# A change to a kernel

A Trainium2 kernel in raw Bass. Each change is traced through the code before it is run; then its result is given, and at the end why.

## The inputs

From the reference program:

~~~python
kernel_name = 'mk_decoder_postln_d1_seqx_r8_eb2bc0'
~~~

The reference program's inputs, by name, type and shape:

~~~text
x: float32 [2, 256, 512]
ctx_4096: float32 [2, 512, 512]
L0_attn_w_attn: float32 [512, 1536]
L0_attn_b_attn: float32 [1536]
L0_attn_w_proj: float32 [512, 512]
L0_attn_b_proj: float32 [512]
L0_xattn_Wq: float32 [512, 4096]
L0_xattn_Wk: float32 [512, 1024]
L0_xattn_Wv: float32 [512, 1024]
L0_xattn_Wo: float32 [4096, 512]
L0_xattn_q_norm_w: float32 [128]
L0_xattn_k_norm_w: float32 [128]
L0_ffn_up: float32 [16, 32, 128]
L0_ffn_down: float32 [16, 128, 32]
L0_ffn_perm: int32 [512]
~~~

## The kernel

This version passes the check below. Parts that the changes do not touch are left out, as marked.

~~~python
from contextlib import ExitStack
import concourse.bass as bass
from concourse import mybir
P = 128
ALU = mybir.AluOpType
ACT = mybir.ActivationFunctionType
AX = mybir.AxisListType
F32 = mybir.dt.float32
F32R = mybir.dt.float32r
I32 = mybir.dt.int32
B, S, D = 2, 256, 512
TOK = B * S
TT = TOK // P
KT = D // P
# ... lines 15 to 34 left out
def f32(ap):
    return ap.bitcast(F32)
# ... lines 37 to 168 left out
            order += [("QM", (1, 1)), ("WL", 2), ("WL", 3)]
        order.append(("XM", j))
        if j > 0:
            order.append(("XI", j - 1))
        order.append(("XE", j))
    parts(1)
    order.append(("XI", UT - 1))
    parts(max(0, ROWS * PARTS - q))
    parts(4)
    order += [("XS", UT), ("XS", UT + 1)]
    parts(1)
    assert q == ROWS * PARTS + 5
    return order
def self_attention_and_keys(nc, d, k):
    with ExitStack() as ctx:
        t = Tensors(nc, ctx)
        xT_hi, xT_lo = k.x1_hi, k.x1_lo
        w_raw = k.wq_raw
        w_hi = t.sb("w_hi", [P, 4, KT, D], F32R)
        w_lo = t.sb("w_lo", [P, 4, KT, D], F32R)
# ... lines 189 to 194 stand in the diff
        cols = t.sb("cols", [P, NCOLS])
        nw = t.sb("nw", [P, 1])
        even = t.sb("even", [P, 1])
        odd = t.sb("odd", [P, 1])
        even_bias = t.sb("even_bias", [P, KT])
        minus_half = k.minus_half
        c_raw, rel = k.k_raw0[:, 0:D], k.k_raw0[:, D:D + S]
        proj_bias = pT[:, 0, 0:2, :].rearrange("p i t -> p (i t)")[:, 0:D]
        nm = t.sb("nm_self", [P, 2, QUAD, 2])
        rsum = t.sb("rsum_self", [P, 2, QUAD, 2])
        rinv = t.sb("rinv_self", [P, 2, QUAD, 2])
        stats = t.sb("stats1", [P, TT, 6])
        mv = t.sb("mv1", [P, TT, 2])
        var = t.sb("var1", [P, TT])
        rstd = t.sb("rstd1", [P, TT])
        k_rows = t.sb("k_rows", [P, KVH, HD])
        k_sq = t.sb("k_sq", [P, KVH // 2, HD])
        k_ss = t.sb("k_ss", [P, KVH])
        k_ms = t.sb("k_ms", [P, KVH])
        k_inv = t.sb("k_inv", [P, KVH])
        kT_st = t.sb("kT_st", [P, KVH, P])
        v_st = t.sb("v_st", [P, KVH, HD])
        x, bank, ident = k.x, k.bank, k.ident
        bias_in, proj_bias_in = t.sem("bias_in"), t.sem("proj_bias_in")
        x_in = [t.sem(f"x_in{j}") for j in range(TT)]
        w_in = [t.sem(f"w_in{i}") for i in range(KT)]
        const, mask, zeros = t.sem("const_ready"), t.sem("mask_ready"), t.sem("zeros_ready")
        xt_ps, xt_hi, xt_lo = t.sem("xt_ps"), t.sem("xt_hi"), t.sem("xt_lo")
        w_his, w_los, late_los = t.sem("w_his"), t.sem("w_los"), t.sem("late_los")
# ... lines 224 to 249 left out
        before = {4: ("K", 0), 7: ("K", 3), 5: ("K", 1), 6: ("K", 2)}
        place, quad, rows_over = {("CT", 0): (1, None)}, 0, {}
        ring_uses = 0
        for what, a in ORDER:
            if what == "S":
                quad = a
            if what == "XT" and quad < NQ - 1:
                place[what, a] = 0, ("E", quad)
                rows_over[quad + 1] = a
                continue
# ... lines 260 to 264 left out
            else:
                continue
# ... lines 267 to 273 left out
            return place[what, a][0]
        def tokens(j):
            return slice(j * P, (j + 1) * P)
        def half_keys(p):
            return slice(p * HALF, (p + 1) * HALF)
        def first_tile(j):
            g, tt = j // 2, j % 2
            return g, tt, slice(tt * GRP + g, tt * GRP + g + 1)
        def rows_of(n):
            b, j = (n % B, n // B) if n < B * CT else ((n - B * CT) // LT, CT + (n - B * CT) % LT)
            return b * KTL + j
        def split_of(p, i):
            if p < 7:
                return w_hi[:, SLOT[p], i, :], w_lo[:, SLOT[p], i, :]
            return k.wq_hi[:, i, :], k.wq_lo[:, i, :]
        @block.sync
        def _(sp):
            def load_weights(p):
                name, g = (("w_attn", 2), ("w_attn", 0), ("w_attn", 1), ("Wk", 0), ("Wk", 1), ("Wv", 0), ("Wv", 1),
                           ("w_proj", 0), ("Wq", 0), ("Wq", 1))[p]
# ... lines 294 to 299 stand in the diff
                        sp.wait_ge(late_los, KT * ON_POOL.index(p - 1) + i + 1)
                    sp.dma_start(w_raw[:, i, :], d[name][i * P:(i + 1) * P, g * D:(g + 1) * D]).then_inc(w_in[i], 16)
            def load_context(n):
                if n >= 1:
                    sp.wait_ge(ct_ps, n)
                sp.dma_start(c_raw, d["ctx"][n % 2, n // 2 * P:(n // 2 + 1) * P, :]).then_inc(c_in, 16)
            load_weights(0)
            sp.dma_start(col_rows[0:3 * KT, :], d["b_attn"].rearrange("(m p) -> m p", p=P)).then_inc(bias_in, 16)
            sp.dma_start(col_rows[3 * KT:3 * KT + 1, :], d["q_norm"].rearrange("(a n) -> a n", a=1)).then_inc(bias_in, 16)
            sp.dma_start(col_rows[3 * KT + 1:NCOLS, :], d["k_norm"].rearrange("(a n) -> a n", a=1)).then_inc(bias_in, 16)
            load_weights(1)
            sp.dma_start(proj_bias, d["b_proj"].rearrange("(a n) -> a n", a=1).to_broadcast([P, D])).then_inc(proj_bias_in, 16)
            load_context(0)
            load_weights(2)
            for p in range(3, 7):
                load_weights(p)
            load_context(1)
            v_view = k.v_dram.rearrange("h p (n e) -> p h n e", e=HD)
            k_view = k.kT_dram.rearrange("h p (n e) -> p h n e", e=P)
            for n in range(ROWS):
# ... lines 320 to 340 left out
        def _(pool):
            nc.gpsimd.memset(ident[:], 0.0).then_inc(const, 1)
# ... lines 343 to 345 left out
            nc.gpsimd.affine_select(out=ident[:], in_=ident[:], compare_op=ALU.not_equal, fill=1.0, base=0,
# ... lines 347 to 351 left out
            pool.wait_ge(const, 4)
            def late_lo(p, i):
                pool.wait_ge(w_his, KT * p + i + 1)
                hi, lo = split_of(p, i)
                nc.gpsimd.tensor_tensor(lo, w_raw[:, i, :], f32(hi), ALU.subtract).then_inc(late_los, 1)
            def alibi(c, i):
                b, m, odds = QUADS[c]
                h = PER_TILE * m + 2 * i + odds
                if c >= 1:
                    pool.wait_ge(s_half, QUAD * (c - 1) + i + 1)
                    pool.wait_ge(s_out, QUAD * (c - 1) + i + 1)
                nc.gpsimd.tensor_scalar(bias[:, i, :], rel, -SLOPES[h], 1.0, ALU.mult, ALU.mult).then_inc(bias_made, 1)
            def normalise(c, half):
                pool.wait_ge(rinv_made, 2 * c + half + 1)
                for i in (2 * half, 2 * half + 1):
                    nc.gpsimd.tensor_scalar(s_sb[:, c % 2, i, 0:P], s_sb[:, c % 2, i, 0:P], rinv[:, c % 2, i, 0:1], 1.0,
                                            ALU.mult, ALU.mult).then_inc(norm_made, 1)
                    nc.gpsimd.tensor_scalar(s_sb[:, c % 2, i, P:3 * P], s_sb[:, c % 2, i, P:3 * P],
                                            rinv[:, c % 2, i, 1:2], 1.0, ALU.mult, ALU.mult).then_inc(norm_made, 1)
# ... lines 371 to 377 stand in the diff
                if what == "WP":
# ... lines 379 to 388 stand in the diff
                        g = r // 2 - 1
                        w = slice(GH * g, GH * (g + 1))
                        pool.wait_ge(kms_made, 2 * n + g + 1)
                        nc.gpsimd.tensor_tensor(k_inv[:, w], k_ms[:, w], minus_half[:, w], ALU.pow).then_inc(kinv_made, 1)
                        pool.wait_ge(kinv_made, 2 * n + g + 1)
                        nc.gpsimd.tensor_tensor(k_rows[:, w, :], k_rows[:, w, :], k_inv[:, w].rearrange("p (h a) -> p h a", a=1)
                                                .to_broadcast([P, GH, HD]), ALU.mult).then_inc(knrm_made, 1)
                elif what == "QM" and a[1] == 0:
                    pool.wait_ge(k.first_ms, a[0] + 1)
                    w = slice(2 * GRP * a[0], 2 * GRP * (a[0] + 1))
                    nc.gpsimd.tensor_tensor(k.q_inv[:, w], k.q_ms[:, w], minus_half[:, w], ALU.pow).then_inc(k.first_inv, 1)
                elif what == "WL":
                    pool.wait_ge(w_his, KT * 9 + a + 1)
                    nc.gpsimd.tensor_tensor(k.wq_lo[:, a, :], w_raw[:, a, :], f32(k.wq_hi[:, a, :]), ALU.subtract)\
                        .then_inc(k.wq_split, 1)
                elif what == "XI":
                    pool.wait_ge(k.rinv_made, a + 1)
                    nc.gpsimd.tensor_scalar(k.prob[:, a, :], k.prob[:, a, :], k.rinv[:, a:a + 1], 1.0, ALU.mult, ALU.mult)\
                        .then_inc(k.prob_made, 1)
                elif what == "LN":
# ... lines 409 to 412 left out
        def _(act):
            def weights_hi(p, i):
                act.wait_ge(w_in[i], 16 * (p + 1))
                nc.scalar.activation(split_of(p, i)[0], w_raw[:, i, :], ACT.Copy).then_inc(w_his, 1)
            def context_hi(n):
                act.wait_ge(ct_ps, n + 1)
                nc.scalar.activation(cT_hi[:, n % 2, :, :], bank[:, bank_of("CT", n), :].rearrange("p (k t) -> p k t", k=KT),
                                     ACT.Copy).then_inc(ct_hi, 1)
# ... lines 421 to 427 left out
            def attention_hi(n):
                b, m, _ = QUADS[2 * n]
                act.wait_ge(o_ps, n + 1)
                nc.scalar.activation(xT_hi[:, m, b * S:(b + 1) * S], bank[:, bank_of("PV", n), 0:S], ACT.Identity,
                                     bias=cols[:, 2 * KT + m:2 * KT + m + 1]).then_inc(at_hi, 1)
            def keys_transposed(n, g):
# ... lines 434 to 436 left out
                nc.scalar.activation(kT_st[:, GH * g:GH * (g + 1), :].rearrange("p h e -> p (h e)"),
                                     bank[:, bank_of("KT", (n, g)), :], ACT.Copy, scale=nw[:]).then_inc(kt_out, 1)
            def part(n, r):
                if r == 0 and n >= 1:
                    act.wait_ge(g_ps, 4 * n)
                    if n >= 2:
                        act.wait_ge(v_store, 16 * (n - 1))
                    nc.scalar.activation(v_st[:, GH:KVH, :].rearrange("p h e -> p (h e)"),
                                         bank[:, bank_of("part", (n - 1, 6)), :], ACT.Copy).then_inc(vg_late, 1)
            def copy_keys(n, g):
                w = slice(GH * g, GH * (g + 1))
                act.wait_ge(g_ps, 4 * n + g + 1)
                if n >= 1:
                    act.wait_ge(kt_ps, 2 * n + g - 1)
                nc.scalar.activation(k_rows[:, w, :].rearrange("p h e -> p (h e)"),
                                     bank[:, bank_of("part", (n, 2 * g)), :], ACT.Copy).then_inc(kg_out, 1)
                act.wait_ge(kg_out, 2 * n + g + 1)
                if 2 * n + g >= 1:
                    act.wait_ge(kss_made, 2 * n + g)
                nc.scalar.activation(k_sq[:], k_rows[:, w, :], ACT.Square).then_inc(ksq_made, 1)
            def take_values_of(j):
                act.wait_ge(v_ps, j + 1)
                for odds in range(2):
                    lanes = slice(odds * SA_DIM, (odds + 1) * SA_DIM)
# ... lines 461 to 468 stand in the diff
            for i in range(KT):
                weights_hi(1, i)
            act.wait_ge(zeros, 2)
            for j in range(TT):
                take_values_of(j)
            act.wait_ge(col_ps, 1)
            nc.scalar.activation(cols[:], bank[:, 0, 0:NCOLS], ACT.Copy).then_inc(col_out, 1)
            act.wait_ge(col_out, 1)
            def queries_of(m):
                act.wait_ge(qk_ps, m + 1)
                nc.scalar.activation(qT[:, m, :], bank[:, 4 + m, :], ACT.Identity, bias=cols[:, m:m + 1])\
                    .then_inc(q_out, 1)
            def keys_of(m):
                act.wait_ge(qk_ps, KT + m + 1)
                nc.scalar.activation(kT_even[:, m, :], bank[:, 4 + m, :], ACT.Identity, bias=even_bias[:, m:m + 1],
                                     scale=even[:]).then_inc(k_out, 1)
            for i in range(KT):
                weights_hi(2, i)
            queries_of(0)
            queries_of(1)
            weights_hi(3, 0)
            weights_hi(3, 1)
            queries_of(2)
            weights_hi(3, 2)
            weights_hi(3, 3)
            weights_hi(4, 0)
            queries_of(3)
            context_hi(0)
            for i in range(1, KT):
                weights_hi(4, i)
            act.wait_ge(nw_made, 2)
            keys_of(0)
            weights_hi(5, 0)
            weights_hi(5, 1)
            keys_of(1)
            weights_hi(5, 2)
            weights_hi(5, 3)
            keys_of(2)
            keys_of(3)
            for what, a in ORDER:
# ... lines 509 to 514 left out
                elif what == "W":
                    if a == 8:
                        act.wait_ge(y_ps, TT)
                    for i in range(KT):
                        weights_hi(a, i)
                elif what == "WH6":
                    weights_hi(6, a)
                elif what == "WP":
                    weights_hi(7, a)
                elif what == "WH":
                    act.wait_ge(q_ps, TT)
                    weights_hi(9, a)
# ... lines 527 to 532 left out
                elif what == "XT":
                    act.wait_ge(x1t_ps, a + 1)
                    nc.scalar.activation(xT_hi[:, :, tokens(a)],
                                         bank[:, bank_of("XT", a), :].rearrange("p (k t) -> p k t", k=KT), ACT.Copy)\
                        .then_inc(x1t_hi, 1)
                elif what == "Q":
                    act.wait_ge(q_ps, a + 1)
                    nc.scalar.activation(k.q[:, a, :], bank[:, a, :], ACT.Copy).then_inc(q_rows_out, 1)
                elif what == "QT":
                    act.wait_ge(k.ring_full, a + 1)
                    nc.scalar.activation(k.qT_hi[:, :, tokens(a)],
                                         bank[:, bank_of("QT", a), :].rearrange("p (g t) -> p g t", g=GRP), ACT.Copy)\
                        .then_inc(k.qt_his, 1)
                elif what == "KS":
                    act.wait_ge(k.k_in[0], 16)
                    for p in range(2):
                        nc.scalar.activation(k.k_hi[:, 0, half_keys(p)], k.k_raw0[:, half_keys(p)], ACT.Copy)\
# ... lines 550 to 557 left out
        def _(dve):
# ... lines 559 to 565 left out
            def early_lo(p, i):
                dve.wait_ge(w_his, KT * p + i + 1)
                hi, lo = split_of(p, i)
                nc.vector.tensor_tensor(lo, w_raw[:, i, :], f32(hi), ALU.subtract).then_inc(w_los, 1)
            def context_lo(n):
                dve.wait_ge(ct_hi, n + 1)
                nc.vector.tensor_tensor(cT_lo[:, n % 2, :, :], bank[:, bank_of("CT", n), :].rearrange("p (k t) -> p k t", k=KT),
                                        f32(cT_hi[:, n % 2, :, :]), ALU.subtract).then_inc(ct_lo, 1)
# ... lines 574 to 582 left out
            def reciprocals(c, half):
                dve.wait_ge(p_made, 2 * QUAD * c + QUAD * (half + 1))
                w = slice(2 * half, 2 * half + 2)
# ... lines 586 to 591 left out
            def attention_lo(n):
                b, m, _ = QUADS[2 * n]
                w = slice(b * S, (b + 1) * S)
                dve.wait_ge(at_hi, n + 1)
                nc.vector.scalar_tensor_tensor(out=xT_lo[:, m, w], in0=bank[:, bank_of("PV", n), 0:S],
                                               scalar=cols[:, 2 * KT + m:2 * KT + m + 1], in1=f32(xT_hi[:, m, w]),
                                               op0=ALU.add, op1=ALU.subtract).then_inc(at_lo, 1)
            def take_values(n):
                dve.wait_ge(g_ps, 4 * n + 3)
                if n >= 1:
                    dve.wait_ge(v_store, 16 * n)
                nc.vector.tensor_copy(v_st[:, 0:GH, :].rearrange("p h e -> p (h e)"),
                                      bank[:, bank_of("part", (n, 4)), :]).then_inc(vg_out, 1)
            def part(n, r):
                if n == ROWS:
                    return
                if r in (3, 5):
                    g = r // 2 - 1
                    dve.wait_ge(ksq_made, 2 * n + g + 1)
                    nc.vector.tensor_reduce(k_ss[:, GH * g:GH * (g + 1)], k_sq[:], AX.X, ALU.add).then_inc(kss_made, 1)
                    w = slice(GH * g, GH * (g + 1))
                    dve.wait_ge(kss_made, 2 * n + g + 1)
# ... lines 614 to 621 stand in the diff
            for i in range(KT):
                early_lo(1, i)
            def odd_keys(m):
                dve.wait_ge(qk_ps, KT + m + 1)
                dve.wait_ge(k_out, m + 1)
                nc.vector.tensor_scalar(kT_odd[:, m, :], bank[:, 4 + m, :], cols[:, KT + m:KT + m + 1],
                                        odd[:], ALU.add, ALU.mult).then_inc(k_odd_out, 1)
            for i in range(KT):
                early_lo(2, i)
            dve.wait_ge(col_out, 1)
            nc.vector.tensor_tensor(nw[:], cols[:, 3 * KT:3 * KT + 1], cols[:, 3 * KT + 1:NCOLS], ALU.mult)\
                .then_inc(nw_made, 1)
            dve.wait_ge(mask, 7)
            nc.vector.tensor_scalar(even_bias[:], cols[:, KT:2 * KT], even[:], None, ALU.mult).then_inc(nw_made, 1)
            for i in range(KT):
                early_lo(3, i)
            early_lo(4, 0)
            context_lo(0)
            for i in range(1, KT):
                early_lo(4, i)
            odd_keys(0)
            early_lo(5, 0)
            early_lo(5, 1)
            odd_keys(1)
            early_lo(5, 2)
            early_lo(5, 3)
            odd_keys(2)
            odd_keys(3)
            for what, a in ORDER:
                if what == "W" and a in ON_VECTOR:
                    for i in range(KT):
                        early_lo(a, i)
                elif what == "WL6":
                    early_lo(6, a)
# ... lines 656 to 677 left out
                elif what == "XL":
                    dve.wait_ge(x1t_hi, a + 1)
                    nc.vector.tensor_tensor(xT_lo[:, :, tokens(a)],
                                            bank[:, bank_of("XT", a), :].rearrange("p (k t) -> p k t", k=KT),
                                            f32(xT_hi[:, :, tokens(a)]), ALU.subtract).then_inc(x1t_lo, 1)
                elif what == "X1":
                    dve.wait_ge(rstd_made, a + 1)
                    nc.vector.tensor_scalar(x[:, a, :], x[:, a, :], mv[:, a, 0:1], rstd[:, a:a + 1],
                                            ALU.subtract, ALU.mult).then_inc(x1_made, 1)
                elif what == "QT":
                    dve.wait_ge(k.qt_his, a + 1)
                    nc.vector.tensor_tensor(k.qT_lo[:, :, tokens(a)],
                                            bank[:, bank_of("QT", a), :].rearrange("p (g t) -> p g t", g=GRP),
                                            f32(k.qT_hi[:, :, tokens(a)]), ALU.subtract).then_inc(k.ring_out, 1)
                elif what == "QM":
                    half, step = a
                    w = slice(2 * GRP * half, 2 * GRP * (half + 1))
                    if step == 0:
                        dve.wait_ge(ss_part, 2 * GRP * (half + 1))
                        nc.vector.tensor_scalar(k.q_ms[:, w], k.q_ss[:, w], 1.0 / HD, RMS_EPS, ALU.mult, ALU.add)\
                            .then_inc(k.first_ms, 1)
                    else:
                        dve.wait_ge(k.first_inv, half + 1)
                        nc.vector.tensor_scalar(k.q_rms[:, w], k.q_inv[:, w], X_SCALE, None, ALU.mult).then_inc(k.first_rms, 1)
                        dve.wait_ge(k.first_rms, half + 1)
                elif what == "KS":
                    for p in range(2):
                        dve.wait_ge(k.first_hi, p + 1)
                        nc.vector.tensor_tensor(k.k_lo[:, 0, half_keys(p)], k.k_raw0[:, half_keys(p)],
                                                f32(k.k_hi[:, 0, half_keys(p)]), ALU.subtract).then_inc(k.k_split, 1)
# ... lines 708 to 717 left out
                elif what == "Q":
                    dve.wait_ge(q_rows_out, a + 1)
                    for g in range(GRP):
                        w = slice(g * HD, (g + 1) * HD)
# ... lines 722 to 726 left out
        def _(pe):
# ... lines 728 to 742 left out
                elif held == "XT":
                    pe.wait_ge(x1t_lo, i + 1)
                elif held == "QT":
                    pe.wait_ge(k.ring_out, i + 1)
                elif held == "Y":
                    pe.wait_ge(y_sum, i[0] + 1)
                elif i[1] < 4:
                    pe.wait_ge(kg_out, 2 * i[0] + i[1] // 2 + 1)
                elif i[1] == 4:
                    pe.wait_ge(vg_out, i[0] + 1)
                else:
                    pe.wait_ge(vg_late, i[0] + 1)
            def context_transposes(n):
                pe.wait_ge(c_in, 16 * (n + 1))
                if n > 0:
                    drained("CT", n)
                for i in range(KT):
                    last = nc.tensor.transpose(bank[:, bank_of("CT", n), tokens(i)], c_raw[:, tokens(i)], ident[:])
                last.then_inc(ct_ps, 1)
# ... lines 762 to 771 stand in the diff
                if i == KT - 1:
# ... lines 773 to 780 stand in the diff
            row_transposes(3)
            for i, j in ((0, 2), (1, 2), (2, 0), (2, 1), (2, 2), (0, 3), (1, 3), (2, 3)):
                values(i, j)
            for j in range(TT):
                values(KT - 1, j)
            pe.wait_ge(bias_in, 48)
            nc.tensor.transpose(bank[:, 0, 0:NCOLS], col_rows[:], ident[0:NCOLS, 0:NCOLS]).then_inc(col_ps, 1)
            for m in range(2 * KT):
                if m == KT:
                    context_transposes(0)
                if m < KT:
                    pe.wait_ge(v_out, 2 * (m + 1))
                else:
                    pe.wait_ge(q_out, m - KT + 1)
                w = tokens(m % KT)
                for i in range(KT):
                    if m % KT == 0:
                        pe.wait_ge(w_los, KT + m + i + 1)
                    last = three_passes(nc, bank[:, 4 + m % KT, :], w_hi[:, 1 + m // KT, i, w], w_lo[:, 1 + m // KT, i, w],
                                        xT_hi[:, i, :], xT_lo[:, i, :], i == 0, i == KT - 1)
                last.then_inc(qk_ps, 1)
            def scores(c):
# ... lines 803 to 814 left out
                for qt in range(LT):
                    for i in range(QUAD):
                        r = slice(32 * i, 32 * (i + 1))
# ... lines 818 to 822 left out
            def transposes(c, i):
                pe.wait_ge(norm_made, 2 * (QUAD * c + i + 1))
                drained("T", (c, i))
                for j in range(3):
                    last = nc.tensor.transpose(bank[:, bank_of("T", (c, i)), tokens(j)], s_sb[:, c % 2, i, tokens(j)], ident[:])
# ... lines 828 to 841 left out
            def key_transposes(n, g):
                pe.wait_ge(knrm_made, 2 * n + g + 1)
                drained("KT", (n, g))
                for h in range(GH):
                    last = nc.tensor.transpose(bank[:, bank_of("KT", (n, g)), tokens(h)], k_rows[:, GH * g + h, :], ident[:])
                last.then_inc(kt_ps, 1)
            def part(n, r):
                if n == ROWS:
                    return
                if r % 2 == 0:
# ... lines 852 to 854 left out
                    elif n == 0:
                        pe.wait_ge(w_los, KT * (ON_VECTOR.index(3 + r // 2) + 1))
# ... lines 857 to 860 left out
                else:
                    if r == 0:
                        pe.wait_ge(x1t_lo, n - B * CT + 1)
                    w = tokens(n - B * CT)
                    rows_hi, rows_lo = xT_hi[:, :, w], xT_lo[:, :, w]
                slot = SLOT[3 + r // 2]
                for i in range(2 * (r % 2), 2 * (r % 2) + 2):
                    last = three_passes(nc, bank[:, bank_of("part", (n, r)), :], rows_hi[:, i, :], rows_lo[:, i, :],
                                        w_hi[:, slot, i, :], w_lo[:, slot, i, :], i == 0, i == KT - 1)
                if r % 2:
                    last.then_inc(g_ps, 1)
            for what, a in ORDER:
# ... lines 873 to 884 left out
                elif what == "Y":
                    j, half = a
                    if half == 0:
# ... lines 888 to 890 left out
                    for i in (2 * half, 2 * half + 1):
                        last = three_passes(nc, bank[:, bank_of("Y", j), :], xT_hi[:, i, tokens(j)], xT_lo[:, i, tokens(j)],
                                            k.wq_hi[:, i, :], k.wq_lo[:, i, :], i == 0, i == KT - 1)
                    if half:
                        last.then_inc(y_ps, 1)
                elif what == "XT":
                    pe.wait_ge(x1_made, a + 1)
                    drained("XT", a)
                    for i in range(KT):
                        last = nc.tensor.transpose(bank[:, bank_of("XT", a), tokens(i)], x[:, a, i * P:(i + 1) * P], ident[:])
                    last.then_inc(x1t_ps, 1)
                elif what == "Q":
                    pe.wait_ge(x1t_lo, a + 1)
                    if a == 0:
                        pe.wait_ge(s_out, QUAD * NQ)
                        pe.wait_ge(w_los, 8 * KT)
                    for i in range(KT):
                        last = three_passes(nc, bank[:, a, :], xT_hi[:, i, tokens(a)], xT_lo[:, i, tokens(a)],
                                            k.wq_hi[:, i, :], k.wq_lo[:, i, :], i == 0, i == KT - 1)
                    last.then_inc(q_ps, 1)
                elif what == "QT":
                    pe.wait_ge(q_rows_out, a + 1)
                    drained("QT", a)
                    for g in range(GRP):
                        last = nc.tensor.transpose(bank[:, bank_of("QT", a), tokens(g)], k.q[:, a, g * HD:(g + 1) * HD], ident[:])
                    last.then_inc(k.ring_full, 1)
                elif what == "XS":
# ... lines 918 to 924 left out
                    for a_hi, k_part, start, stop in ((k.qT_hi, k.k_hi, True, False), (k.qT_hi, k.k_lo, False, False),
                                                      (k.qT_lo, k.k_hi, False, True)):
                        for p in range(2):
                            last = nc.tensor.matmul(bank[:, 2 * (a % 2) + p, 0:HALF], a_hi[:, g, tokens(tt)],
# ... lines 929 to 956 left out
        self.use, self.bank = {}, {}
# ... lines 958 to 997 left out
def cross_attention(nc, d, k):
    with ExitStack() as ctx:
# ... lines 1000 to 1004 left out
        wo_hi = t.sb("wo_hi", [P, GRP, D], F32R)
        wo_lo = t.sb("wo_lo", [P, GRP, D], F32R)
# ... lines 1007 to 1011 left out
        wo_raw = t.sb("wo_raw", [P, GRP, D])
        x, bank, ident = k.x, k.bank, k.ident
# ... lines 1014 to 1051 left out
        def column(u, j):
            g, tt = tile_of(u, j)
            return slice(tt * GRP + g, tt * GRP + g + 1)
        def columns(b):
            return slice(2 * b * GRP, 2 * (b + 1) * GRP)
        @block.sync
        def _(sp):
            wq_view = d["Wq"].rearrange("(k p) (h n) -> h p k n", p=P, n=D)
# ... lines 1060 to 1102 left out
            sp.dma_start(perm_row_i, d["perm"].rearrange("(a n) -> a n", a=1).to_broadcast([P, D])).then_inc(perm_in, 16)
# ... lines 1104 to 1106 left out
        def _(pool):
# ... lines 1108 to 1114 left out
            def split(hi, lo, raw, count, done):
                nc.gpsimd.tensor_scalar(hi, raw, 1.0, 1.0, ALU.mult, ALU.mult).then_inc(piece_hi, 1)
                pool.wait_ge(piece_hi, count + 1)
                nc.gpsimd.tensor_tensor(lo, raw, f32(hi), ALU.subtract).then_inc(done, 1)
            def keys(b, piece, i, count):
                w = slice(piece * HALF, (piece + 1) * HALF)
                wait_alone(k_in[b], 16 * i + 16)
                split(k_hi[:, b, w], k_lo[:, b, w], k_raw[b][:, w], count, k_split)
            def values(b, piece, i, count):
                w = slice(piece * HALF, (piece + 1) * HALF)
                wait_alone(v_in[b], 16 * i + 16)
                split(v_hi[:, b, w], v_lo[:, b, w], v_raw[:, b, w], count, v_split)
# ... lines 1127 to 1140 left out
            def permutation():
                nc.gpsimd.iota(index_row, [[1, D]], base=0, channel_multiplier=0,
# ... lines 1143 to 1153 left out
            def body(turn):
# ... lines 1155 to 1158 left out
                if turn.first:
# ... lines 1160 to 1163 left out
                    values(1, 0, i, c)
                else:
                    norms(0, (0,))
                    wait_alone(o_full, UNITS * i)
                    values(1, 0, i, c)
                    norms(0, (1, 2, 3))
                values(1, 1, i, c + 1)
# ... lines 1171 to 1185 left out
                if turn.more:
                    wait_alone(o_full, UNITS * i + 2)
                    values(0, 0, i + 1, c + 8)
# ... lines 1189 to 1194 left out
                if turn.more:
                    inverse_rms(0, i + 1)
                    values(0, 1, i + 1, c + 9)
# ... lines 1198 to 1214 left out
        def _(act):
            def take_queries(tt, use, at):
                act.wait_ge(ring_full, use + 1)
                nc.scalar.activation(q[:, tt, :], bank[:, at, :], ACT.Copy).then_inc(q_out, 1)
            def split_queries(tt, use, at):
                act.wait_ge(ring_full, use + 1)
                nc.scalar.activation(qT_hi[:, :, tt * P:(tt + 1) * P], bank[:, at, :].rearrange("p (g t) -> p g t", g=GRP),
                                     ACT.Copy).then_inc(qt_his, 1)
# ... lines 1223 to 1229 left out
            for p in range(2):
                w = slice(p * HALF, (p + 1) * HALF)
                nc.scalar.activation(v_hi[:, 0, w], v_raw[:, 0, w], ACT.Copy).then_inc(first_values_hi, 1)
            def body(turn):
                i = turn.i
                for s in range(UNITS):
                    for what, a in turn.scalar_order(s):
                        if what == "E":
                            exponentials(TILES * i + UT * (s + 1) + a, (s + 1) % UNITS, a, 2 * (a % 2))
                        elif what == "T":
                            act.wait_ge(ring_full, turn.use[s, what, a] + 1)
                            nc.scalar.activation(pT_hi[:, a, :], bank[:, turn.bank[s, what, a], :], ACT.Copy)\
# ... lines 1242 to 1246 left out
                        elif what == "O":
                            act.wait_ge(o_full, UNITS * i + s + 1)
                            g, rows = 2 * (s % 2), slice(s // 2 * S, (s // 2 + 1) * S)
                            nc.scalar.activation(oT_hi[:, g:g + 2, rows], bank[:, 7, :].rearrange("p (g t) -> p g t", g=2),
                                                 ACT.Copy).then_inc(o_his, 1)
            turns(act, body)
            nc.scalar.activation(k.warm[:], ident[:, 0:1], ACT.Gelu).then_inc(k.warm_done, 1)
            for j in range(2):
                act.wait_ge(k.x2t_ps, j + 1)
                nc.scalar.activation(k.x1_hi[:, :, j * P:(j + 1) * P], bank[:, j, :].rearrange("p (k t) -> p k t", k=KT), ACT.Copy)\
                    .then_inc(k.x2t_hi, 1)
        @block.vector
        def _(dve):
            nc.vector.memset(flag[:], 0.0).then_inc(begun, 1)
            def sum_squares(tt, i, use, at):
                dve.wait_ge(q_out, TT * i + tt + 1 - TT)
                for g in range(GRP):
                    w = slice(g * HD, (g + 1) * HD)
# ... lines 1265 to 1278 left out
            def split_queries(tt, i, at):
                dve.wait_ge(qt_his, TT * i + tt + 1)
                w = slice(tt * P, (tt + 1) * P)
                nc.vector.tensor_tensor(qT_lo[:, :, w], bank[:, at, :].rearrange("p (g t) -> p g t", g=GRP),
                                        f32(qT_hi[:, :, w]), ALU.subtract).then_inc(ring_out, 1)
# ... lines 1284 to 1304 left out
            def normalise(i):
                dve.wait_ge(rstd_made, i + 1)
                nc.vector.tensor_scalar(x[:, i, :], x[:, i, :], k.mv[:, 0, i, 0:1], k.rstd[:, i:i + 1],
                                        ALU.subtract, ALU.mult).then_inc(x2_made, 1)
            def x2_lo(j):
                dve.wait_ge(k.x2t_hi, j + 1)
                w = slice(j * P, (j + 1) * P)
                nc.vector.tensor_tensor(k.x1_lo[:, :, w], bank[:, j, :].rearrange("p (k t) -> p k t", k=KT),
                                        f32(k.x1_hi[:, :, w]), ALU.subtract).then_inc(k.x2t_lo, 1)
            for p in range(2):
                w = slice(p * HALF, (p + 1) * HALF)
                dve.wait_ge(first_values_hi, p + 1)
                nc.vector.tensor_tensor(v_lo[:, 0, w], v_raw[:, 0, w], f32(v_hi[:, 0, w]), ALU.subtract).then_inc(v_split, 1)
            def body(turn):
                i = turn.i
                for s in range(UNITS):
                    u, n = (s + 1) % UNITS, TILES * i + UT * (s + 1)
                    for what, a in turn.vector_order(s):
# ... lines 1323 to 1326 left out
                        elif what == "T":
                            dve.wait_ge(pt_his, KTL * (UNITS * i + s) + a + 1)
                            nc.vector.tensor_tensor(pT_lo[:, a, :], bank[:, turn.bank[s, what, a], :],
                                                    f32(pT_hi[:, a, :]), ALU.subtract).then_inc(ring_out, 1)
# ... lines 1331 to 1336 left out
                        elif what == "O":
                            dve.wait_ge(o_his, UNITS * i + s + 1)
                            g, rows = 2 * (s % 2), slice(s // 2 * S, (s // 2 + 1) * S)
                            nc.vector.tensor_tensor(oT_lo[:, g:g + 2, rows],
                                                    bank[:, 7, :].rearrange("p (g t) -> p g t", g=2),
                                                    f32(oT_hi[:, g:g + 2, rows]), ALU.subtract).then_inc(o_out, 1)
# ... lines 1343 to 1346 left out
                if not turn.more:
# ... lines 1348 to 1351 left out
                    normalise(0)
# ... lines 1353 to 1355 left out
                    normalise(1)
# ... lines 1357 to 1359 left out
                    normalise(2)
# ... lines 1361 to 1363 left out
        def _(pe):
            def ring_free(use):
                pe.wait_ge(ring_out, use - RING + 1)
            def queries(tt, use, at):
                ring_free(use)
                for m in range(KT):
                    w = slice(tt * P, (tt + 1) * P)
# ... lines 1371 to 1373 left out
            def transposed_queries(tt, i, use, at, first=False):
# ... lines 1375 to 1378 left out
                for g in range(GRP):
                    last = nc.tensor.transpose(bank[:, at, g * P:(g + 1) * P], q[:, tt, g * HD:(g + 1) * HD], ident[:])
                last.then_inc(ring_full, 1)
            def scores(n, u, j, at):
                g, tt = tile_of(u, j)
                b, w = u // 2, slice(tt * P, (tt + 1) * P)
# ... lines 1385 to 1391 left out
            def output(tt, i, use, at, heads=range(GRP)):
                pe.wait_ge(o_out, UNITS * i + 2 * (tt // 2) + 2)
                w = slice(tt * P, (tt + 1) * P)
# ... lines 1395 to 1411 left out
            def x2_transposes(j):
                pe.wait_ge(x2_made, j + 1)
                pe.wait_ge(exp_made, TILES * KVH)
                for i in range(KT):
                    last = nc.tensor.transpose(bank[:, j, i * P:(i + 1) * P], x[:, j, i * P:(i + 1) * P], ident[:])
                last.then_inc(k.x2t_ps, 1)
            def body(turn):
                i = turn.i
                for s in range(UNITS):
                    u, b = (s + 1) % UNITS, s // 2
                    for what, a in turn.tensor_order(s):
                        use, at = turn.use.get((s, what, a)), turn.bank.get((s, what, a))
                        if what == "S":
                            if turn.first and s == 0 and a < 2:
                                continue
# ... lines 1427 to 1433 left out
                        elif what == "T":
                            if not (turn.first and use < RING):
                                ring_free(use)
                            for j in range(UT):
# ... lines 1438 to 1441 left out
                                last = nc.tensor.transpose(bank[:, at, j * P:(j + 1) * P],
                                                           prob[:, UT * (s % 2) + j, a * P:(a + 1) * P], ident[:])
                            last.then_inc(ring_full, 1)
                        elif what == "O":
# ... lines 1446 to 1450 left out
                            w = slice(a * HD, (a + 1) * HD)
# ... lines 1452 to 1481 left out
def feed_forward(nc, d, k, block):
    with ExitStack() as ctx:
# ... lines 1484 to 1487 left out
        up, up_hi, up_lo = by_head(wo_raw[:, 0, :]), by_head(k.k_hi[:, 0, 0:D]), by_head(k.k_lo[:, 0, 0:D])
        down = wo_raw[:, 1, :].rearrange("p (t q e) -> p t q e", q=HPT, e=FD)
        xT_hi, xT_lo = k.x1_hi, k.x1_lo
# ... lines 1491 to 1498 left out
        x, bank, ident, gather, scatter = k.x, k.bank, k.ident, k.gather, k.scatter
# ... lines 1500 to 1503 left out
        x2_made, xt_ps, xt_hi, xt_lo = k.x2_made, k.x2t_ps, k.x2t_hi, k.x2t_lo
# ... lines 1505 to 1514 left out
        last_z = bank[:, Z_BANK[TT - 1]:Z_BANK[TT - 1] + 2, 0:D // 2]
        HALF_D = D // 2
        X3_BANK = (3, 0)
        def columns(half):
            return slice(half * HALF_D, (half + 1) * HALF_D)
        def last_chunks(half):
            return slice(2 * half, 2 * half + 2), bank[:, X3_BANK[half], 0:2 * P].rearrange("p (k t) -> p k t", k=2)
        def tokens(j):
            return slice(j * P, (j + 1) * P)
# ... lines 1524 to 1526 left out
        def _(sp):
# ... lines 1528 to 1531 left out
            for i in range(TT):
# ... lines 1533 to 1536 left out
                sp.dma_start(d["out"].rearrange("b s d -> (b s) d")[tokens(i), :], x[:, i, :])\
# ... lines 1538 to 1540 left out
        def _(pool):
            def residual_lo(j):
                pool.wait_ge(res_his, j + 1)
                nc.gpsimd.tensor_tensor(res_lo[:, j, :], x[:, j, :], f32(res_hi[:, j, :]), ALU.subtract).then_inc(res_los, 1)
# ... lines 1545 to 1547 left out
            nc.gpsimd.tensor_tensor(up_lo, up, f32(up_hi), ALU.subtract).then_inc(up_los, 1)
# ... lines 1549 to 1560 left out
        def _(act):
            def permuted_hi(i):
                act.wait_ge(t_ps, i + 1)
                nc.scalar.activation(tT_hi[:, i, :], bank[:, 4 + i, :], ACT.Copy).then_inc(t_hi, 1)
# ... lines 1565 to 1569 left out
            def residual_hi(j):
                act.wait_ge(x2_made, j + 1)
                nc.scalar.activation(res_hi[:, j, :], x[:, j, :], ACT.Copy).then_inc(res_his, 1)
            nc.scalar.activation(ident_r, ident[:], ACT.Copy).then_inc(ident_out, 1)
            residual_hi(0)
            residual_hi(1)
            act.wait_ge(xt_ps, 3)
            nc.scalar.activation(xT_hi[:, :, tokens(2)], bank[:, 2, :].rearrange("p (k t) -> p k t", k=KT), ACT.Copy)\
                .then_inc(xt_hi, 1)
            residual_hi(2)
            for half in range(2):
                act.wait_ge(x3t_ps, half + 1)
                chunks, rows = last_chunks(half)
                nc.scalar.activation(xT_hi[:, chunks, tokens(3)], rows, ACT.Copy).then_inc(x3t_hi, 1)
# ... lines 1584 to 1589 left out
            nc.scalar.activation(yT_hi[:, KT - 1, :], bank[:, Y_BANK[KT - 1], :], ACT.Copy).then_inc(last_y_hi, 1)
# ... lines 1591 to 1595 left out
        def _(dve):
# ... lines 1597 to 1616 left out
            dve.wait_ge(xt_hi, 3)
            nc.vector.tensor_tensor(xT_lo[:, :, tokens(2)], bank[:, 2, :].rearrange("p (k t) -> p k t", k=KT),
                                    f32(xT_hi[:, :, tokens(2)]), ALU.subtract).then_inc(xt_lo, 1)
            dve.wait_ge(k.rstd_made, TT)
            nc.vector.tensor_scalar(x[:, TT - 1, :], x[:, TT - 1, :], k.mv[:, 0, TT - 1, 0:1], k.rstd[:, TT - 1:TT],
                                    ALU.subtract, ALU.mult).then_inc(x2_made, 1)
            for half in range(2):
                dve.wait_ge(x3t_hi, half + 1)
                chunks, rows = last_chunks(half)
                nc.vector.tensor_tensor(xT_lo[:, chunks, tokens(3)], rows, f32(xT_hi[:, chunks, tokens(3)]), ALU.subtract)\
                    .then_inc(x3t_lo, 1)
            def permuted_lo(i):
                dve.wait_ge(t_hi, i + 1)
                nc.vector.tensor_tensor(tT_lo[:, i, :], bank[:, 4 + i, :], f32(tT_hi[:, i, :]), ALU.subtract).then_inc(t_lo, 1)
            def result_split(i):
# ... lines 1632 to 1637 left out
                nc.vector.tensor_tensor(yT_lo[:, i, :], bank[:, Y_BANK[i], :], f32(yT_hi[:, i, :]), ALU.subtract)\
# ... lines 1639 to 1648 left out
            for half in range(2):
                dve.wait_ge(z_ps, TT + half)
                nc.vector.bn_stats(last_stats[:, half, :], last_z[:, half, :]).then_inc(y_stats, 1)
                if half == 0:
# ... lines 1653 to 1659 left out
            nc.vector.tensor_scalar(x[:, TT - 1, :].rearrange("p (a e) -> p a e", a=2), last_z, k.mv[:, 1, TT - 1, 0:1],
                                    k.rstd[:, 2 * TT - 1:2 * TT], ALU.subtract, ALU.mult).then_inc(last_ln_made, 1)
        @block.tensor
        def _(pe):
            def transposes(j):
                pe.wait_ge(x2_made, j + 1)
                if j == TT - 1:
                    pe.wait_ge(xt_lo, 2)
                for i in range(KT):
                    if j < TT - 1:
                        at = bank[:, j, tokens(i)]
                    else:
                        at = bank[:, X3_BANK[i // 2], tokens(i % 2)]
                    last = nc.tensor.transpose(at, x[:, j, i * P:(i + 1) * P], ident[:])
                    if j == TT - 1 and i % 2:
                        last.then_inc(x3t_ps, 1)
                if j < TT - 1:
                    last.then_inc(xt_ps, 1)
            def permute(i, b):
                w = slice(b * S, (b + 1) * S)
                for j in range(KT):
                    if b == B - 1 and i == 0 and j % 2 == 0:
                        pe.wait_ge(x3t_lo, j // 2 + 1)
                    nc.tensor.matmul(bank[:, 4 + i, w], gather[:, j, tokens(i)], xT_hi[:, j, w], start=j == 0, stop=False)
                    last = nc.tensor.matmul(bank[:, 4 + i, w], gather[:, j, tokens(i)], xT_lo[:, j, w], start=False,
# ... lines 1685 to 1687 left out
            def up_products(i):
# ... lines 1689 to 1695 left out
                for weights, rows, first, last in ((up_hi, tT_hi, True, False), (up_lo, tT_hi, False, False),
                                                   (up_hi, tT_lo, False, True)):
                    for r in range(HPT):
                        q = slice(FD * r, FD * (r + 1))
# ... lines 1700 to 1713 left out
            def scatter_group(i, j, half=None):
                pe.wait_ge(y_lo, i + 1)
                w = slice(j * P, (j + 1) * P)
                at, cols = (bank[:, Z_BANK[j], :], slice(0, D)) if half is None else (last_z[:, half, :], columns(half))
# ... lines 1718 to 1721 left out
            def residual(j, half=None):
                pe.wait_ge(ident_out, 1)
                pe.wait_ge(res_los, j + 1)
                at, cols = (bank[:, Z_BANK[j], :], slice(0, D)) if half is None else (last_z[:, half, :], columns(half))
# ... lines 1726 to 1732 left out
            pe.wait_ge(xt_lo, 2)
# ... lines 1734 to 1739 left out
            pe.wait_ge(xt_lo, TT - 1)
# ... lines 1741 to 1761 left out
            for half in range(2):
                residual(TT - 1, half)
                for i in range(KT):
                    scatter_group(i, TT - 1, half)
# ... lines 1766 to 1793 left out
def build(nc, d):
    with ExitStack() as ctx:
        t = Tensors(nc, ctx)
        k = Kept()
        k.x = t.sb("x_rows", [P, TT, D])
        k.x1_hi = t.sb("x1_hi", [P, KT, TOK], F32R)
        k.x1_lo = t.sb("x1_lo", [P, KT, TOK], F32R)
        k.wq_raw = t.sb("wq_raw", [P, KT, D])
        k.wq_hi = t.sb("wq_hi", [P, KT, D], F32R)
        k.wq_lo = t.sb("wq_lo", [P, KT, D], F32R)
        k.q = t.sb("q_rows", [P, TT, D])
        k.q_sq = t.sb("q_sq", [P, TT, D])
# ... lines 1806 to 1819 left out
        k.ident = t.sb("ident", [P, P])
        k.flag = t.sb("flag", [P, 1])
        k.warm, k.warm_done = t.sb("gelu_warm", [P, 1]), t.sem("gelu_warm_done")
        k.bank = ctx.enter_context(nc.psum_tensor("bank", [P, 8, 512], F32))
# ... lines 1824 to 1833 left out
_INS = {"x": "x", "ctx": "ctx_4096", "w_attn": "L0_attn_w_attn", "b_attn": "L0_attn_b_attn",
# ... lines 1835 to 1837 left out
def kernel(**inputs):
# ... lines 1839 to 1847 left out
    d["out"] = nc.dram_tensor("out", (B, S, D), F32, kind="ExternalOutput").ap()
    build(nc, d)
    return run_bass_kernel_spmd(nc, [arrays], core_ids=[0]).results[0]["out"]
~~~

## The check

Each version is built for the chip and then run in the instruction-level simulator with its race detector on. The run must end, and the outputs must be finite and agree with the reference within bounds. A version can fail by a data race, a semaphore race, a deadlock, NaN or inf, wrong values, a read of memory that it has not written, or a refusal by the build. The simulator fills memory that was never written with NaN and refuses most reads of bytes that still belong to an earlier tile.

## Change 1, to the kernel above

~~~diff
--- before.py
+++ after.py
@@ -189,6 +189,7 @@
         qT, kT_even, kT_odd, bias, s_sb, pT, cT_hi, cT_lo = k.of_first_stage
         SLOT = (0, 1, 2, 3, 0, 1, 2)
         ON_VECTOR, ON_POOL = (0, 1, 2, 3, 4, 5, 6, 8), (7,)
+        FIRST_BANK = (0, 7)
         padded = [v[:].rearrange("p t (g e) -> p t g e", e=2 * SA_DIM) for v in (k.q_sq, k.q)]
         NCOLS = 3 * KT + 2
         col_rows = t.sb("col_rows", [NCOLS, P])
@@ -294,6 +295,7 @@
                 for i in range(KT):
                     if p == 0:
                         sp.dma_start(x[:, i, :], d["x"].rearrange("b s d -> (b s) d")[tokens(i), :]).then_inc(x_in[i], 16)
+                        continue
                     elif p - 1 in ON_VECTOR:
                         sp.wait_ge(w_los, KT * ON_VECTOR.index(p - 1) + i + 1)
                     else:
@@ -371,7 +373,7 @@
             for i in range(QUAD):
                 alibi(0, i)
             pool.wait_ge(proj_bias_in, 16)
-            pool.wait_ge(xt_ps, TT)
+            pool.wait_ge(xt_ps, TT + 1)
             for j in range(TT):
                 nc.gpsimd.tensor_tensor(x[:, j, :], x[:, j, :], proj_bias, ALU.add).then_inc(xb_made, 1)
             for what, a in ORDER:
@@ -379,10 +381,14 @@
                     late_lo(7, a)
                 elif what == "R":
                     c, half = a
+                    keys_ahead = a == (7, 0)
+                    if keys_ahead:
+                        normalise(c, half)
                     if c + 1 < NQ:
                         alibi(c + 1, 2 * half)
                         alibi(c + 1, 2 * half + 1)
-                    normalise(c, half)
+                    if not keys_ahead:
+                        normalise(c, half)
                 elif what == "part":
                     n, r = a
                     if r in (3, 5) and n < ROWS:
@@ -461,8 +467,18 @@
                     nc.scalar.activation(padded[odds][:, j, :, lanes],
                                          bank[:, 4 + j, :].rearrange("p (g e) -> p g e", e=2 * SA_DIM)[:, :, lanes],
                                          ACT.Copy).then_inc(v_out, 1)
-            for j in range(TT):
-                act.wait_ge(xt_ps, j + 1)
+            for i in range(KT):
+                nc.scalar.dma_start(w_raw[:, i, :], d["w_attn"][i * P:(i + 1) * P, 2 * D:3 * D]).then_inc(w_in[i], 16)
+            def first_rows_hi(half):
+                act.wait_ge(xt_ps, half + 1)
+                chunks = slice(2 * half, 2 * half + 2)
+                nc.scalar.activation(xT_hi[:, chunks, tokens(0)], bank[:, FIRST_BANK[half], 0:2 * P]
+                                     .rearrange("p (k t) -> p k t", k=2), ACT.Copy).then_inc(xt_hi, 1)
+            first_rows_hi(0)
+            weights_hi(0, 0)
+            first_rows_hi(1)
+            for j in range(1, TT):
+                act.wait_ge(xt_ps, j + 2)
                 nc.scalar.activation(xT_hi[:, :, tokens(j)], bank[:, j, :].rearrange("p (k t) -> p k t", k=KT), ACT.Copy)\
                     .then_inc(xt_hi, 1)
                 weights_hi(0, j)
@@ -614,8 +630,17 @@
                     nc.vector.tensor_scalar(k_ms[:, w], k_ss[:, w], 1.0 / HD, RMS_EPS, ALU.mult, ALU.add).then_inc(kms_made, 1)
                 if r == 6:
                     take_values(n)
-            for j in range(TT):
-                dve.wait_ge(xt_hi, j + 1)
+            def first_rows_lo(half):
+                dve.wait_ge(xt_hi, half + 1)
+                chunks = slice(2 * half, 2 * half + 2)
+                nc.vector.tensor_tensor(xT_lo[:, chunks, tokens(0)], bank[:, FIRST_BANK[half], 0:2 * P]
+                                        .rearrange("p (k t) -> p k t", k=2), f32(xT_hi[:, chunks, tokens(0)]), ALU.subtract)\
+                    .then_inc(xt_lo, 1)
+            first_rows_lo(0)
+            early_lo(0, 0)
+            first_rows_lo(1)
+            for j in range(1, TT):
+                dve.wait_ge(xt_hi, j + 2)
                 nc.vector.tensor_tensor(xT_lo[:, :, tokens(j)], bank[:, j, :].rearrange("p (k t) -> p k t", k=KT),
                                         f32(xT_hi[:, :, tokens(j)]), ALU.subtract).then_inc(xt_lo, 1)
                 early_lo(0, j)
@@ -762,10 +787,22 @@
             def row_transposes(j):
                 pe.wait_ge(x_in[j], 16)
                 for i in range(KT):
-                    last = nc.tensor.transpose(bank[:, j, tokens(i)], x[:, j, i * P:(i + 1) * P], ident[:])
+                    at = bank[:, j, tokens(i)] if j > 0 else bank[:, FIRST_BANK[i // 2], tokens(i % 2)]
+                    last = nc.tensor.transpose(at, x[:, j, i * P:(i + 1) * P], ident[:])
+                    if j == 0 and i == 1:
+                        last.then_inc(xt_ps, 1)
                 last.then_inc(xt_ps, 1)
+            def first_values():
+                pe.wait_ge(xt_hi, 1)
+                pe.wait_ge(w_his, 1)
+                nc.tensor.matmul(bank[:, 4, :], xT_hi[:, 0, tokens(0)], w_hi[:, 0, 0, :], start=True, stop=False)
+                pe.wait_ge(xt_lo, 1)
+                nc.tensor.matmul(bank[:, 4, :], xT_lo[:, 0, tokens(0)], w_hi[:, 0, 0, :], start=False, stop=False)
+                row_transposes(1)
+                pe.wait_ge(w_los, 1)
+                nc.tensor.matmul(bank[:, 4, :], xT_hi[:, 0, tokens(0)], w_lo[:, 0, 0, :], start=False, stop=False)
             def values(i, j):
-                pe.wait_ge(xt_lo, j + 1)
+                pe.wait_ge(xt_lo, j + 2 if j > 0 or i > 1 else 1)
                 pe.wait_ge(w_los, i + 1)
                 last = three_passes(nc, bank[:, 4 + j, :], xT_hi[:, i, tokens(j)], xT_lo[:, i, tokens(j)],
                                     w_hi[:, 0, i, :], w_lo[:, 0, i, :], i == 0, i == KT - 1)
@@ -773,8 +810,7 @@
                     last.then_inc(v_ps, 1)
             pe.wait_ge(const, 4)
             row_transposes(0)
-            row_transposes(1)
-            values(0, 0)
+            first_values()
             row_transposes(2)
             for i, j in ((0, 1), (1, 0), (1, 1)):
                 values(i, j)
~~~

### Trace

1. Hunks in order.
 - `FIRST_BANK = (0, 7)`: a new constant in the first stage.
 - `load_weights`: `continue` after the `x` load when p is 0, so SP no longer loads `w_raw` for p = 0.
 - Pool: the `xt_ps` wait goes from TT to TT + 1.
 - Pool "R": for a == (7, 0), `normalise` precedes the two `alibi` calls.
 - ACT: four DMAs into `w_raw` with `w_in[i]`; the row-0 copy splits into `first_rows_hi(0)` and `(1)` over banks 0 and 7; later waits become j + 2.
 - DVE: the same split for `xT_lo`, waits j + 2.
 - PE: row 0 transposes into banks 0 and 7 with two increments; `first_values` replaces `values(0, 0)`; `values` gets a new `xt_lo` threshold.

2. Weight loading. Is the p = 0 slab the same data? The table gives ("w_attn", 2), columns 2·512 to 3·512; the new DMA reads `2 * D:3 * D`, the same rows i·P to (i+1)·P, into `w_raw[:, i, :]`, +16 on `w_in[i]`. The type and shape match the SP form. The Trainium skill's DMA page allows plain copies from the ACT queue. No earlier access to `w_raw` is printed in this first stage, so nothing has to be waited for.

3. Can the two issuing queues confuse `w_in[i]`? SP's p = 1 load waits `w_los` ≥ KT·0 + i + 1. That count comes from `early_lo(0, i)`, which waited `w_his` ≥ i + 1, which `weights_hi(0, i)` gives after waiting `w_in[i]` ≥ 16. So the ACT transfer has its full 16 before SP issues the next one, and both readers of `w_raw` are finished. `weights_hi(1, i)` waits 32, reachable only with both. On one semaphore the two transfers are never in flight together.

4. `xt_ps`. Row 0: +1 at i == 1, +1 at i == 3. Rows 1, 2, 3 give one each. The values are 1, 2, 3, 4, 5. ACT waits 1 and 2 for the halves, then j + 2 = 3, 4, 5 for j = 1, 2, 3. Pool waits TT + 1 = 5 before adding `proj_bias` into `x` in place, so every transpose has read `x`. These counts agree.

5. `xt_hi` and `xt_lo`. ACT issues half 0 (1), `weights_hi(0, 0)`, half 1 (2), then rows 1 to 3 (3, 4, 5). DVE waits 1, 2, 3, 4, 5 and adds to `xt_lo` in the same order. `values(i, j)` for j > 0 waits j + 2: 3, 4, 5 for rows 1, 2, 3. For j = 0: i = 1 waits 1, chunk 1 lying in half 0 (chunks 0, 1); i = 2 and 3 wait 2, chunks 2, 3. Does the low threshold leave i = 1 short of `xT_hi`? No: `xt_lo` 1 implies `xt_hi` 1, and half 0 covers both chunks.

6. Shapes. `bank[:, FIRST_BANK[half], 0:2 * P]` has 256 columns, rearranged to [P, 2, 128]; the destination `xT_hi[:, chunks, tokens(0)]` is [P, 2, 128]. PE writes chunk i to bank FIRST_BANK[i // 2], columns `tokens(i % 2)`: chunks 0, 1 in bank 0 at 0:256, chunks 2, 3 in bank 7 at 0:256. Every read column was written. The DVE operation has one PSUM tensor and one SBUF tensor, within the PSUM page's limit of one tensor input from PSUM.

7. Bank collisions. Could PE write bank 0 while ACT reads it after `xt_ps` 1? The chunks 2, 3 go to bank 7, so no. Bank 7 is read by ACT after `xt_ps` 2, then by DVE after `xt_hi` 2. The next printed writer of bank 7 is `values(0, 3)` (4 + 3 = 7), after `xt_lo` ≥ 5, which is past the DVE read at 2. Bank 0's next printed writer is the `col_rows` transpose, behind the same PE wait. Bank 1 is written by `row_transposes(1)` for the first time inside `first_values`, and its CT reuse by `context_transposes(0)` comes after `xt_lo` 5. No overlap on these banks.

8. Accumulation in bank 4. `first_values` runs hi·hi with start=True, lo·hi, then hi·lo, all stop=False: the three partial products of chunk 0. The transposes of row 1 between them go to bank 1, and the PSUM page has start clear only its own bank. `values(1..3, 0)` continue with start False and stop at i = 3. `values(0, 0)` appears in no later list, since the loops name (1,0), (2,0) and `values(KT - 1, j)`, so chunk 0 is counted once. Each operand has a wait: `xt_hi` 1, `w_his` 1, `xt_lo` 1, `w_los` 1.

9. Cycle at the start? PE waits `xt_hi` 1 and `w_his` 1; ACT gives them from `xt_ps` 1 and `w_in[0]`, the DMAs having been issued ahead of them. ACT's half 1 needs `xt_ps` 2, which PE gave before its wait. DVE gives `xt_lo` 1, then `w_los` 1 after `w_his` 1, neither needing row 1. ACT row 1 needs `xt_ps` 3, from `row_transposes(1)`, which PE issues after `xt_lo` 1. `values(1, 0)` needs `w_los` 2, from `early_lo(0, 1)` after `xt_hi` 3 and `w_his` 2. Row 2's transposes precede `values(0, 1)`, so ACT row 2 is fed. `row_transposes(3)` feeds row 3. `w_his` increments remain i = 0, 1, 2, 3. No cycle.

10. The Pool swap at (7, 0). `normalise(7, 0)` waits `rinv_made` ≥ 15, then writes `s_sb[:, 1, 0..1, :]`; `alibi(8, 0)` and `(8, 1)` keep their waits, `s_half` and `s_out` ≥ 29 and 30, counts of quad 7. The operations touch disjoint memory (`s_sb`, `bias`), and each semaphore keeps its own order, so no race arises.

11. Can the swap close a cycle? It would if DVE's quad-8 bias additions for i = 0, 1 stood before its `reciprocals(7, 0)`, since they need `bias_made`. ORDER there and the DVE branches for scores are left out. What is printed: biases 2, 3 of quad 8 are made at R (7, 1), after `normalise(7, 0)` in both versions. So a whole quad-8 addition ahead of `reciprocals(7, 0)` would already hang the passing code; only a split order would break from the swap. `reciprocals(7, 0)` itself waits on `p_made` ≥ 60, quad 7's own exponentials. No printed line makes it need quad 8's bias. This stays the one residual risk.

12. Weighing. Counts, banks, shapes and the two-queue weight load all close. The riskiest new access is the row-0 half in bank 7, shared with `values(0, 3)`, closed by `xt_lo` ≥ 5. The swap at (7, 0) leaves a possible deadlock that no printed line supports. The forecast is a pass.

Verdict before the run: it passes the check (chance of passing: 81 in 100).

### Result

The version passed the check. It also gave the right result on a Trainium2 chip.

## Why change 1 passed

A near version failed with a data race:

~~~text
PsumBankConflict: PSUM bank conflict (core 0): Activation READ(bank) and the earlier PE WRITE(bank) both use PSUM bank 0, partitions 0-31, and nothing orders them: the earlier instruction is PE instruction #4 and engine Activation is only synchronized with PE instructions through #2.
Prior Instruction I-2242 :  PE Matmult out=[dt.float32@bank_set+384:[[4096, 128], [1, 128]]] in=[dt.float32@ident_set:[[128, 128], [1, 128]], dt.float32@x_rows_set+384:[[2048, 128], [1, 128]]] start_tensor_calc=True stop_tensor_calc=True is_transpose=True tile_size=(128, 128) tile_position=(0, 0)  update:S[xt_ps]++1
[cut]
~~~

From that version to this one:

~~~diff
--- before.py
+++ after.py
@@ -190,4 +190,5 @@
         SLOT = (0, 1, 2, 3, 0, 1, 2)
         ON_VECTOR, ON_POOL = (0, 1, 2, 3, 4, 5, 6, 8), (7,)
+        FIRST_BANK = (0, 7)
         padded = [v[:].rearrange("p t (g e) -> p t g e", e=2 * SA_DIM) for v in (k.q_sq, k.q)]
         NCOLS = 3 * KT + 2
@@ -472,5 +473,5 @@
                 act.wait_ge(xt_ps, half + 1)
                 chunks = slice(2 * half, 2 * half + 2)
-                nc.scalar.activation(xT_hi[:, chunks, tokens(0)], bank[:, 0, 2 * half * P:2 * (half + 1) * P]
+                nc.scalar.activation(xT_hi[:, chunks, tokens(0)], bank[:, FIRST_BANK[half], 0:2 * P]
                                      .rearrange("p (k t) -> p k t", k=2), ACT.Copy).then_inc(xt_hi, 1)
             first_rows_hi(0)
@@ -633,5 +634,5 @@
                 dve.wait_ge(xt_hi, half + 1)
                 chunks = slice(2 * half, 2 * half + 2)
-                nc.vector.tensor_tensor(xT_lo[:, chunks, tokens(0)], bank[:, 0, 2 * half * P:2 * (half + 1) * P]
+                nc.vector.tensor_tensor(xT_lo[:, chunks, tokens(0)], bank[:, FIRST_BANK[half], 0:2 * P]
                                         .rearrange("p (k t) -> p k t", k=2), f32(xT_hi[:, chunks, tokens(0)]), ALU.subtract)\
                     .then_inc(xt_lo, 1)
@@ -787,5 +788,6 @@
                 pe.wait_ge(x_in[j], 16)
                 for i in range(KT):
-                    last = nc.tensor.transpose(bank[:, j, tokens(i)], x[:, j, i * P:(i + 1) * P], ident[:])
+                    at = bank[:, j, tokens(i)] if j > 0 else bank[:, FIRST_BANK[i // 2], tokens(i % 2)]
+                    last = nc.tensor.transpose(at, x[:, j, i * P:(i + 1) * P], ident[:])
                     if j == 0 and i == 1:
                         last.then_inc(xt_ps, 1)
~~~

The place most easily broken is the split of row 0. Activation starts on chunks 0 and 1 after `act.wait_ge(xt_ps, half + 1)` with half 0, when PE may still be transposing chunks 2 and 3. What keeps it safe is `FIRST_BANK[i // 2]`: PE writes those later chunks into bank 7, while Activation reads bank 0, `0:2 * P`.

The near version kept all four chunks in bank 0 and separated the halves only by columns. Its message names the PE write at `bank_set+384`, which is chunk 3, as PE instruction #4, with Activation synchronized only through #2. PE #2 is likely the chunk-1 transpose that increments `xt_ps`, and the unnamed read is likely `first_rows_hi(0)`.

The deciding rule comes from the Trainium skill's PSUM page, and the message matches it: two engines on one bank and 32-partition quadrant must be ordered, even at disjoint columns.

Reusing bank 7 is also safe. Its next printed writer, `values(0, 3)`, waits for `xt_lo` 5, after the second half's reads counted by `xt_lo` 2. Separate banks likewise keep DVE's first-half read off the bank of Activation's second-half read. The message shown does not report that pair, so this last point rests on the code and the PSUM page alone.

The trace in hindsight. The forecast was right. Step 7 decided it: chunks 2 and 3 go to bank 7, so the Activation read of bank 0 meets no PE write. Recounting gives `xt_ps` 5 in total, `xt_lo` 5 before `values(0, 3)`, and `rinv_made` 15 and `p_made` 60 for quad 7. Step 11 left open a possible deadlock from the swap at (7, 0), because ORDER and the DVE score branches are left out. The run closes that doubt for this build. Step 10 also relies on QUAD being 4 and on quad 8 existing; neither constant is printed.

To carry over. When a change lets a second engine start on part of a PSUM result while PE is still writing the rest, check that the two parts lie in different banks or quadrants, since disjoint columns of one bank are not enough. Then check the next writer of the extra bank.
